# A change to a kernel

A Trainium2 kernel in raw Bass. Each change is traced through the code before it is run; then its result is given, and at the end why.

## The inputs

From the reference program:

~~~python
kernel_name = 'mk_conv_seq_d2_conv_nchw512_r2_df1198'
~~~

The reference program's inputs, by name, type and shape:

~~~text
x: float32 [4, 256, 32, 32]
L0_conv_wq: float32 [256, 256]
L0_conv_wk: float32 [256, 256]
L0_conv_wv: float32 [256, 256]
L0_conv_dw_kernel: float32 [768, 1, 5, 5]
L0_conv_pw_kernel: float32 [768, 8, 1, 1]
L0_conv_proj_kernel: float32 [256, 512, 1, 1]
L0_conv_bn_gamma: float32 [256]
L0_conv_bn_beta: float32 [256]
L0_conv_bn_mean: float32 [256]
L0_conv_bn_var: float32 [256]
L1_conv_f_w: float32 [256, 256]
L1_conv_f_b: float32 [256]
L1_conv_g_w: float32 [256, 256]
L1_conv_g_b: float32 [256]
L1_conv_h_w: float32 [256, 256]
L1_conv_h_b: float32 [256]
L1_conv_o_w: float32 [256, 256]
L1_conv_o_b: float32 [256]
~~~

## The kernel

This version passes the check below. Parts that the changes do not touch are left out, as marked.

~~~python
from contextlib import ExitStack
import numpy as np
import concourse.bass as bass
from concourse import mybir
ALU = mybir.AluOpType
ACT = mybir.ActivationFunctionType
AX = mybir.AxisListType
F32 = mybir.dt.float32
F32R = mybir.dt.float32r
P = 128
B = 4
C = 256
SIDE = 32
N = SIDE * SIDE
CK = C // P
HALF = N // 2
NB = N // P
D = 8
HEADS = C // D
HPT = P // D
TILES = 3 * CK
TAPS = 5
PAD = TAPS // 2
ROW = SIDE + PAD
IMG = (SIDE + 2 * PAD) * ROW + PAD
IMG += -IMG % 4
KV0 = PAD * ROW
RB = -(-SIDE * ROW // P)
SCW = P + 1
SDW = P + HPT
ATT_EPS = 1e-15
BN_EPS = 1e-5
NORM_EPS = 1e-5
NTAPS = TAPS * TAPS
DVE_TILES = (2, 3, 0, 1)
POOL_TILES = (4, 5)
SHARED_TILE, SHARED_TAPS = 1, 10
KV_TILES = (2, 4, 5, 3)
Q_TILES = (0, 1)
DVE_SEQ = [(t, i) for t in DVE_TILES for i in range(SHARED_TAPS * (t == SHARED_TILE), NTAPS)]
DVE_TAPS = len(DVE_SEQ)
KV_TAPS = sum(t not in Q_TILES for t, _ in DVE_SEQ)
POOL_SEQ = [(t, i) for i in range(NTAPS) for t in POOL_TILES]
SHARED_AT = 24
for _i in range(SHARED_TAPS):
    POOL_SEQ.insert(SHARED_AT + 2 * _i, (SHARED_TILE, _i))
PRODUCTS = len(POOL_SEQ)
ADD_SEQ = [(t, i) for t, i in POOL_SEQ if i > 0]
POOL_ADDS = len(ADD_SEQ)
SHARED_ADDS = max(m for m, (t, _) in enumerate(ADD_SEQ) if t == SHARED_TILE) + 1
RSTD_AT = 21
CARRY = 17
TAPS_VALUES = 10
PRODUCTS_VALUES = 5
A_BANKS = 4
D_BANKS = 2
A_RAWKV, A_RAWQ, A_KVT, A_PWQ, A_PWKV, A_TR, A_HT = 2 * len(KV_TILES), 2 * len(Q_TILES), RB, 2 * CK, NB, 2 * CK, NB // 2
D_SC, D_OUT, D_PROJ, D_FG = 1, NB, 2 * CK, 4 * CK
A_FIRST = A_RAWKV + A_KVT + A_RAWQ + A_TR
A_BODY = A_FIRST + A_PWQ + A_PWKV + A_TR + A_HT
D_FIRST = D_SC + D_OUT
D_BODY = 2 * D_FIRST + D_PROJ + D_FG
def conv_seq_kernel(nc, x, wqkv, dw, pw, proj, bn, fgw, hw, ow, l1b, masks, out):
    with ExitStack() as ctx:
        def sb(name, shape, dt=F32):
            return ctx.enter_context(nc.sbuf_tensor(name, shape, dt))
        def sem(name):
            return ctx.enter_context(nc.semaphore(name))
# ... lines 69 to 72 left out
        conv = sb("conv", [P, TILES, N])
# ... lines 74 to 78 left out
        oc = sb("oc", [P, 4, N])
        x1 = sb("x1", [P, CK, N])
# ... lines 81 to 90 left out
        dw_sb = sb("dw_sb", [P, TILES, NTAPS])
# ... lines 92 to 96 left out
        ident = mask_sb[:, 0:P]
# ... lines 98 to 119 left out
        ps = ctx.enter_context(nc.psum_tensor("ps", [P, 8, 512], F32))
        acc = ps[:, 6:8, :].rearrange("p a n -> p (a n)").rearrange("p (y x) -> p y x", x=SIDE)
        w_loaded = sem("w_loaded")
# ... lines 123 to 126 left out
        prep_dve = sem("prep_dve")
        prep_pe = sem("prep_pe")
        prep_pool = sem("prep_pool")
        hi_ready = sem("hi_ready")
        lo_ready = sem("lo_ready")
        a_full = sem("a_full")
        a_free = sem("a_free")
        d_full = sem("d_full")
        d_free = sem("d_free")
        conv_dve = sem("conv_dve")
        prod_ready = sem("prod_ready")
        conv_pool = sem("conv_pool")
# ... lines 139 to 155 left out
        STEPS_OUT = 2 * NB
        STEPS_BODY = 2 * STEPS_OUT + 2 * CK
        PREP_STEPS = 4
        def a_base(b):
            return A_FIRST + A_BODY * b
        def d_base(b):
            return D_FIRST + D_BODY * b
        def a_offsets(with_next):
            o, at = {}, 0
            for name, n in (("pwkv", A_PWKV), ("raw_kv", A_RAWKV * with_next), ("kvt", A_KVT * with_next),
                            ("pwq", A_PWQ), ("raw_q", A_RAWQ * with_next), ("tr_pw", A_TR), ("tr_raw", A_TR * with_next), ("ht", A_HT)):
                o[name] = at
                at += n
            return o
        def d_offsets(with_next):
            o, at = {}, 0
            for name, n in (("sc_pw", D_SC), ("out_pw", D_OUT), ("sc_raw", D_SC * with_next),
                            ("out_raw", D_OUT * with_next), ("proj", D_PROJ), ("fg", D_FG)):
                o[name] = at
                at += n
            return o
        FIRST_A = {"raw_kv": 0, "kvt": A_RAWKV, "raw_q": A_RAWKV + A_KVT, "tr_raw": A_RAWKV + A_KVT + A_RAWQ}
        FIRST_D = {"sc_raw": 0, "out_raw": D_SC}
        def a_bank(slot):
            return ps[:, slot % A_BANKS, :]
        def d_bank(slot):
            return ps[:, 4 + slot % D_BANKS, :]
        def tap_view(t, i):
            o = i // TAPS * ROW + i % TAPS
            return raw[:, t, o:o + SIDE * ROW].rearrange("p (y x) -> p y x", x=ROW)[:, :, 0:SIDE]
        block = ctx.enter_context(nc.Block())
        @block.sync
        def _(sp):
            def load_x(b):
                sp.dma_start(x_in[:], x[b]).then_inc(x_loaded, 16)
            def load_residual(b):
                sp.dma_start(x1[:], x[b]).then_inc(res_loaded, 16)
# ... lines 193 to 209 left out
            sp.dma_start(fg_st, fgw).then_inc(w_loaded, 16)
            sp.dma_start(hw_st, hw).then_inc(w_loaded, 16)
            sp.dma_start(ow_st, ow).then_inc(w_loaded, 16)
            sp.dma_start(pw_sb[:], pw).then_inc(w_loaded, 16)
            sp.dma_start(proj_sb[:], proj).then_inc(w_loaded, 16)
            load_residual(0)
            sp.wait_ge(lo_ready, 2)
            load_x(1)
            with sp.Fori(0, B - 2) as b:
                body(b, True, True)
            body(B - 2, True, False)
            body(B - 1, False, False)
        @block.tensor
        def _(pe):
            def wait_slot(free, count, banks):
                if not isinstance(count, int) or count >= banks:
                    pe.wait_ge(free, count - banks + 1)
# ... lines 227 to 234 left out
            def raw_qkv(b, base, slot, tiles):
                for u in range(2 * len(tiles)):
                    t, h = tiles[u // 2], u % 2
                    if u < 2:
                        pe.wait_ge(lo_ready, 2 * b + h + 1)
                    wait_slot(a_free, base + u, A_BANKS)
                    cols = slice(h * HALF, (h + 1) * HALF)
                    split_product(a_bank(slot + u), [
                        (wqkv_hi[:, k, t * P:(t + 1) * P], wqkv_lo[:, k, t * P:(t + 1) * P],
                         hi[:, k, cols], lo[:, k, cols]) for k in range(CK)]).then_inc(a_full, 1)
            def kv_transposes(b, base, slot, raw_done):
                pe.wait_ge(a_free, raw_done)
                for j in range(A_KVT):
                    wait_slot(a_free, base + j, A_BANKS)
                    n = min(P, IMG - KV0 - j * P)
                    for t in range(CK, TILES):
                        c0 = (t - CK) * P
                        mm = pe.transpose(a_bank(slot + j)[0:n, c0:c0 + P],
                                          raw[:, t, KV0 + j * P:KV0 + j * P + n], ident)
                    mm.then_inc(a_full, 1)
            def scores(base, slot, kv_done, blocks):
                pe.wait_ge(a_free, kv_done)
                wait_slot(d_free, base, D_BANKS)
                dst = d_bank(slot)
                for h in range(CK):
                    for j in range(blocks):
                        mm = pe.matmul(dst[:, h * C:h * C + SCW], kt[:, j, h * P:(h + 1) * P],
                                       vt[:, j, h, 0:SCW], start=(j == 0), stop=(j == blocks - 1))
                mm.then_inc(d_full, 1)
# ... lines 264 to 273 left out
            def out_transposes(base, slot, out_done):
                for u in range(A_TR):
                    t, h = u // 2, u % 2
                    pe.wait_ge(d_free, out_done)
                    wait_slot(a_free, base + u, A_BANKS)
                    for i in range(4):
                        mm = pe.transpose(a_bank(slot + u)[:, i * P:(i + 1) * P],
                                          ot[:, 4 * h + i, t * P:(t + 1) * P], ident)
                    mm.then_inc(a_full, 1)
# ... lines 283 to 306 left out
            def values(b, q):
                pe.wait_ge(t_free, 16 * b + 8 * (q + 1))
                for c in range(CK):
                    for j in range(NB):
                        mm = pe.matmul(ps[:, 4 + c, :], ht[:, j, c * P:(c + 1) * P], pt[:, j, :],
                                       start=(j == 0), stop=(j == NB - 1))
                    mm.then_inc(pv_full, 1)
            def body(b, with_next):
                ao, do = a_offsets(with_next), d_offsets(with_next)
                a0, d0 = a_base(b), d_base(b)
                pe.wait_ge(conv_dve, DVE_TAPS * b + KV_TAPS)
                pe.wait_ge(conv_pool, POOL_ADDS * (b + 1))
                for j in range(A_PWKV):
                    u = ao["pwkv"] + j
                    wait_slot(a_free, a0 + u, A_BANKS)
                    for t in range(CK, TILES):
                        c0 = (t - CK) * P
# ... lines 324 to 328 left out
                scores(d0, 0, a0 + ao["pwkv"] + A_PWKV, NB)
                if with_next:
                    kv_transposes(b + 1, a0 + ao["kvt"], ao["kvt"], a0 + ao["kvt"])
                pe.wait_ge(conv_dve, DVE_TAPS * (b + 1))
                for i in range(A_PWQ):
                    t, h = i // 2, i % 2
                    u = ao["pwq"] + i
                    wait_slot(a_free, a0 + u, A_BANKS)
                    pe.matmul(a_bank(u), pw_sb[:, t, :], conv[:, t, h * HALF:(h + 1) * HALF],
                              start=True, stop=True).then_inc(a_full, 1)
# ... lines 339 to 397 left out
            mm.then_inc(prep_pe, 1)
            pe.wait_ge(prep_dve, 2)
            raw_qkv(0, 0, 0, KV_TILES)
            kv_transposes(0, FIRST_A["kvt"], FIRST_A["kvt"], A_RAWKV)
            raw_qkv(0, FIRST_A["raw_q"], FIRST_A["raw_q"], Q_TILES)
            scores(FIRST_D["sc_raw"], 0, FIRST_A["kvt"] + A_KVT, RB)
            outputs(FIRST_D["out_raw"], FIRST_D["out_raw"], FIRST_A["raw_q"] + A_RAWQ)
            out_transposes(FIRST_A["tr_raw"], FIRST_A["tr_raw"], D_FIRST)
            pe.wait_ge(a_free, A_FIRST)
            with pe.Fori(0, B - 1) as b:
                body(b, True)
            body(B - 1, False)
        @block.scalar
        def _(act):
            def split_x(b):
                act.wait_ge(x_loaded, 16 * (b + 1))
                for h in range(2):
                    cols = slice(h * HALF, (h + 1) * HALF)
                    act.activation(hi[:, :, cols], x_in[:, :, cols], ACT.Copy).then_inc(hi_ready, 1)
            def raw_qkv(base, slot, tiles, products):
                for u in range(2 * len(tiles)):
# ... lines 419 to 424 left out
                    act.copy(raw_img[:, t, y0:y0 + SIDE // 2, PAD:PAD + SIDE],
                             src.rearrange("p (y x) -> p y x", x=SIDE)).then_inc(a_free, 1)
                    products(u)
            def conv_products(b, images, used, first, last):
                for n in range(first, min(last, PRODUCTS)):
                    t, i = POOL_SEQ[n]
                    if n == 0 or (t == SHARED_TILE and i == 0):
                        act.wait_ge(a_free, images[t in Q_TILES])
                    if i == 0:
                        if used is not None:
                            act.wait_ge(a_full, used[t in Q_TILES])
                        dst = conv[:, t, :]
                    else:
                        m = ADD_SEQ.index((t, i))
                        if m >= 2:
                            act.wait_ge(conv_pool, POOL_ADDS * b + m - 1)
                        dst = prod[:, m % 2, :]
                    act.activation(dst.rearrange("p (y x) -> p y x", x=SIDE), tap_view(t, i), ACT.Copy,
                                   scale=dw_sb[:, t, i:i + 1]).then_inc(prod_ready, 1)
            def keys_values(base, slot, units, used, products):
                if used is not None:
                    act.wait_ge(d_full, used)
                for j in range(units):
                    act.wait_ge(a_full, base + j + 1)
                    src = a_bank(slot + j)
                    act.activation(kt[:, j, :], src[:, 0:C], ACT.Relu)
                    act.copy(vt[:, j, :, 0:P], src[:, C:2 * C].rearrange("p (h d) -> p h d", h=CK)).then_inc(a_free, 1)
                    products(j)
            def out_transposes(base, slot, o0, products):
                for u in range(A_TR):
                    t, h = u // 2, u % 2
                    act.wait_ge(a_full, base + u + 1)
                    act.copy(oc[:, o0 + t, h * HALF:(h + 1) * HALF], a_bank(slot + u)).then_inc(a_free, 1)
                    products(u)
            def none(u):
                pass
            def body(b, with_next):
                ao, do = a_offsets(with_next), d_offsets(with_next)
                a0, d0 = a_base(b), d_base(b)
                done = [0]
                def products(n):
                    if with_next:
                        conv_products(b + 1, (a0 + ao["kvt"], a0 + ao["raw_q"] + A_RAWQ),
                                      (a0 + ao["raw_kv"], a0 + ao["pwq"] + A_PWQ), done[0], done[0] + n)
                        done[0] += n
                def every(k):
                    return lambda u: products(1) if u % k == k - 1 else None
                if with_next:
                    split_x(b + 1)
                keys_values(a0 + ao["pwkv"], ao["pwkv"], A_PWKV, None, none)
                if with_next:
                    act.wait_ge(conv_dve, DVE_TAPS * b + KV_TAPS)
                    act.wait_ge(conv_pool, POOL_ADDS * (b + 1))
                    raw_qkv(a0 + ao["raw_kv"], ao["raw_kv"], KV_TILES, none)
                    products(2)
                    keys_values(a0 + ao["kvt"], ao["kvt"], A_KVT, d0 + do["sc_pw"] + D_SC, every(2))
                for i in range(A_PWQ):
                    t, h = i // 2, i % 2
                    u = ao["pwq"] + i
                    act.wait_ge(a_full, a0 + u + 1)
                    act.activation(qp[:, t, h * HALF:(h + 1) * HALF], a_bank(u), ACT.Relu).then_inc(a_free, 1)
                act.wait_ge(res_loaded, 16 * (b + 1))
                for k in range(CK):
                    mm = act.activation(x1[:, k, :], x1[:, k, :], ACT.Identity, bias=bn_shift[:, k:k + 1])
                mm.then_inc(res_biased, 1)
                if with_next:
                    products(2)
                    act.wait_ge(conv_dve, DVE_TAPS * (b + 1))
                    raw_qkv(a0 + ao["raw_q"], ao["raw_q"], Q_TILES, every(1))
                out_transposes(a0 + ao["tr_pw"], ao["tr_pw"], CK, every(2))
                products(8)
                if with_next:
                    act.wait_ge(d_full, d0 + do["proj"] + D_PROJ)
                    out_transposes(a0 + ao["tr_raw"], ao["tr_raw"], 0, every(1))
                for u in range(A_HT):
                    s = ao["ht"] + u
                    act.wait_ge(a_full, a0 + s + 1)
                    act.copy(ht[:, 2 * u:2 * u + 2, :],
                             a_bank(s).rearrange("p (i c) -> p i c", i=2)).then_inc(a_free, 1)
                    if u % 2:
                        products(1)
                for c in range(CK):
                    act.wait_ge(norm_ready, CK * b + c + 1)
                    act.activation(hi[:, c, :], nf[:, c, :], ACT.Copy).then_inc(norm_hi, 1)
                for u in range(D_FG):
                    w, c, h = u // 4, (u // 2) % 2, u % 2
                    act.wait_ge(d_full, d0 + do["fg"] + u + 1)
                    act.activation((f_hi, g_hi)[w][:, c, h * HALF:(h + 1) * HALF], d_bank(do["fg"] + u),
                                   ACT.Identity, bias=(f_b, g_b)[w][:, c:c + 1]).then_inc(fg_hi_ready, 1)
                    if u % 4 == 3:
                        products(1)
                def exps(i):
                    act.wait_ge(max_ready, 8 * b + i + 1)
                    if i >= 2:
                        act.wait_ge(t_full, 16 * b + 2 * (i - 2) + 2)
                    pair = 2 * (i % 2)
                    act.activation(qp[:, i % 2, :], ps[:, pair:pair + 2, :].rearrange("p a n -> p (a n)"), ACT.Exp,
                                   bias=neg_max[:, i:i + 1], accum_out=row_sum[:, i:i + 1]).then_inc(exp_done, 1)
                def normalise(i):
                    act.wait_ge(exp_done, 8 * b + i + 1)
                    act.wait_ge(rcp_ready, 8 * b + i + 1)
                    act.mul(qp[:, i % 2, :], qp[:, i % 2, :], row_rcp[:, i:i + 1]).then_inc(p_ready, 1)
# ... lines 527 to 533 left out
                                 ps[:, 4 + u, :].rearrange("p (j q) -> p j q", j=4)).then_inc(t_free, 1)
                for i in range(NB + 2):
                    if i == NB // 2 + 2:
                        products(PRODUCTS_VALUES)
                    if i < NB:
                        exps(i)
                        products(i % 2)
                    if 1 <= i <= NB:
                        normalise(i - 1)
                    if i >= 2:
# ... lines 544 to 550 left out
            act.wait_ge(prep_pe, 1)
            act.copy(oh_w[:], ps[:, 6, :].rearrange("p (k m) -> p k m", k=CK)).then_inc(prep_act, 1)
            act.wait_ge(prep_pool, 1)
            raw_qkv(0, 0, KV_TILES, none)
            act.wait_ge(prep_dve, 2)
            conv_products(0, (A_RAWKV, None), None, 0, 2)
            done = [2]
            def products(u):
                conv_products(0, (None, FIRST_A["raw_q"] + A_RAWQ), None, done[0], done[0] + 1)
                done[0] += 1
            keys_values(FIRST_A["kvt"], FIRST_A["kvt"], A_KVT, None, products)
            raw_qkv(FIRST_A["raw_q"], FIRST_A["raw_q"], Q_TILES, products)
            out_transposes(FIRST_A["tr_raw"], FIRST_A["tr_raw"], 0, products)
            conv_products(0, (None, FIRST_A["raw_q"] + A_RAWQ), None, done[0], PRODUCTS)
            act.wait_ge(prep_dve, 3)
            with act.Fori(0, B - 1) as b:
                body(b, True)
            body(B - 1, False)
        @block.vector
        def _(dve):
            def tap(dst, t, i, before=acc):
                w = dw_sb[:, t, i:i + 1]
                if i == 0:
                    return dve.tensor_scalar(dst, tap_view(t, i), w, None, ALU.mult)
                return dve.scalar_tensor_tensor(dst, tap_view(t, i), w, before, ALU.mult, ALU.add)
            def images(kv0, q0):
                return lambda t: (q0 + 2 * (Q_TILES.index(t) + 1) if t in Q_TILES
                                  else kv0 + 2 * (KV_TILES.index(t) + 1))
            def conv_taps(b, made, used, first, last):
                for n in range(first, min(last, DVE_TAPS)):
                    t, i = DVE_SEQ[n]
                    if n == 0 or DVE_SEQ[n - 1][0] != t:
                        dve.wait_ge(a_free, made(t))
                    if n > 0 or not isinstance(b, int):
                        dve.wait_ge(conv_dve, DVE_TAPS * b + n)
                    final = conv[:, t, :].rearrange("p (y x) -> p y x", x=SIDE)
                    if t == SHARED_TILE and i == SHARED_TAPS:
                        dve.wait_ge(conv_pool, POOL_ADDS * b + SHARED_ADDS)
                        tap(acc, t, i, final).then_inc(conv_dve, 1)
                        continue
                    if i == NTAPS - 1 and used is not None:
                        dve.wait_ge(a_full, used[t in Q_TILES])
                    tap(final if i == NTAPS - 1 else acc, t, i).then_inc(conv_dve, 1)
                return last
            def split_x(b):
                for h in range(2):
                    dve.wait_ge(hi_ready, 2 * b + h + 1)
                    cols = slice(h * HALF, (h + 1) * HALF)
                    dve.tensor_tensor(lo[:, :, cols], x_in[:, :, cols], hi[:, :, cols].bitcast(F32),
                                      ALU.subtract).then_inc(lo_ready, 1)
            def scores(base, slot):
                dve.wait_ge(d_full, base + 1)
                src = d_bank(slot)
                for h in range(CK):
                    num0, den0 = (HPT, 0) if h == 0 else (0, P)
                    dve.tensor_tensor(sd[:, h, num0:num0 + P], src[:, h * C:h * C + P], mask_blk, ALU.mult)
                    op = dve.tensor_scalar(sd[:, h, den0:den0 + HPT], mask_head, src[:, h * C + P:h * C + P + 1], None,
                                           ALU.mult)
                op.then_inc(d_free, 1)
# ... lines 610 to 626 left out
            def body(b, with_next):
# ... lines 628 to 631 left out
                def taps(n):
                    if with_next:
                        last = min(done[0] + n, DVE_TAPS - CARRY)
                        conv_taps(b + 1, images(a0 + ao["raw_kv"], a0 + ao["raw_q"]),
                                  (a0 + ao["raw_kv"], a0 + ao["pwq"] + A_PWQ), done[0], last)
                        done[0] = last
                if with_next:
                    split_x(b + 1)
                conv_taps(b, lambda t: a0, (a0, a0), DVE_TAPS - CARRY, DVE_TAPS)
                scores(d0, 0)
                taps(6)
                outputs(d0 + do["out_pw"], do["out_pw"], s0, None, lambda n: None)
                if with_next:
                    taps(8)
                    scores(d0 + do["sc_raw"], do["sc_raw"])
                    taps(2)
                    outputs(d0 + do["out_raw"], do["out_raw"], s0 + STEPS_OUT,
                            a0 + ao["tr_pw"] + A_TR, lambda n: None)
                    taps(3)
                st = s0 + (2 if with_next else 1) * STEPS_OUT
                dve.wait_ge(res_biased, b + 1)
                def statistics(c):
                    dve.wait_ge(d_free, d0 + do["proj"] + 2 * (c + 1))
                    for h in range(2):
                        op = dve.bn_stats(stats[:, c, h, :], x1[:, c, h * HALF:(h + 1) * HALF])
                    op.then_inc(dve_step, 1)
                    dve.wait_ge(dve_step, st + 2 * c + 1)
                    taps(1)
                    dve.bn_aggr(mv[:, c, :], stats[:, c, :, :]).then_inc(dve_step, 1)
                    dve.wait_ge(dve_step, st + 2 * c + 2)
                    dve.tensor_scalar(stat_ve[:, c:c + 1], mv[:, c, 1:2], NORM_EPS, None, ALU.add).then_inc(var_ready, 1)
                def normalise(c):
                    dve.wait_ge(rstd_ready, CK * b + c + 1)
                    dve.tensor_scalar(nf[:, c, :], x1[:, c, :], mv[:, c, 0:1], stat_rstd[:, c:c + 1],
                                      ALU.subtract, ALU.mult).then_inc(norm_ready, 1)
                for u in range(D_PROJ):
                    c, h = u // 2, u % 2
                    cols = slice(h * HALF, (h + 1) * HALF)
                    dve.wait_ge(d_full, d0 + do["proj"] + u + 1)
                    dve.scalar_tensor_tensor(x1[:, c, cols], d_bank(do["proj"] + u), bn_scale[:, c:c + 1],
                                             x1[:, c, cols], ALU.mult, ALU.add).then_inc(d_free, 1)
                    if u != 3:
                        taps(2)
                    if u == 2:
                        statistics(0)
                statistics(1)
                normalise(0)
                taps(1)
                normalise(1)
                for c in range(CK):
                    dve.wait_ge(norm_hi, CK * b + c + 1)
# ... lines 683 to 685 left out
                for u in range(D_FG):
# ... lines 687 to 689 left out
                    dve.scalar_tensor_tensor((f_lo, g_lo)[w][:, c, cols], d_bank(do["fg"] + u),
                                             (f_b, g_b)[w][:, c:c + 1], (f_hi, g_hi)[w][:, c, cols].bitcast(F32),
                                             ALU.add, ALU.subtract).then_inc(d_free, 1)
                    taps(1)
                def final(q, taps_between):
                    cols = slice(q * HALF, (q + 1) * HALF)
                    for c in range(CK):
                        if c == 1:
                            taps(taps_between)
                        dve.wait_ge(pv_full, 4 * b + 2 * q + c + 1)
                        dve.scalar_tensor_tensor(x1[:, c, cols], ps[:, 4 + c, :], oh_b[:, c:c + 1], x1[:, c, cols],
                                                 ALU.add, ALU.add).then_inc(pv_free, 1)
                for i in range(NB + 1):
# ... lines 703 to 707 left out
                    if i >= 1:
                        dve.wait_ge(exp_done, 8 * b + i)
                        dve.reciprocal(row_rcp[:, i - 1:i], row_sum[:, i - 1:i]).then_inc(rcp_ready, 1)
                        taps(2 + i % 2 if i != NB // 2 + 2 else TAPS_VALUES)
                    if i == NB // 2 + 2:
                        final(0, 0)
                taps(8)
                final(1, 5)
                taps(DVE_TAPS)
            def head_dens(src):
                groups = src[:, 0:CK * SDW].rearrange("p (c g) -> p c g", g=HPT)
                return groups[:, 0:CK * SDW // HPT:CK * SDW // HPT - 1, :]
# ... lines 720 to 735 left out
            dve.tensor_tensor(oh_b, ps[:, 7, 0:CK], o_b, ALU.add).then_inc(dve_step, 1)
            dve.wait_ge(dve_step, 4)
            dve.wait_ge(prep_act, 3)
            conv_taps(0, images(0, FIRST_A["raw_q"]), None, 0, 12)
            scores(FIRST_D["sc_raw"], 0)
            outputs(FIRST_D["out_raw"], FIRST_D["out_raw"], PREP_STEPS, None, lambda n: None)
            conv_taps(0, images(0, FIRST_A["raw_q"]), None, 12, DVE_TAPS - CARRY)
            with dve.Fori(0, B - 1) as b:
                body(b, True)
            body(B - 1, False)
        @block.gpsimd
        def _(pool):
            def rstd(b, c):
                pool.wait_ge(var_ready, CK * b + c + 1)
                pool.tensor_tensor(stat_rstd[:, c:c + 1], stat_ve[:, c:c + 1], minus_half[:, c:c + 1],
                                   ALU.pow).then_inc(rstd_ready, 1)
            def conv_adds(b, first, last):
                for m in range(first, last):
                    t, i = ADD_SEQ[m]
                    pool.wait_ge(prod_ready, PRODUCTS * b + POOL_SEQ.index((t, i)) + 1)
                    if i >= 2:
                        pool.wait_ge(conv_pool, POOL_ADDS * b + ADD_SEQ.index((t, i - 1)) + 1)
                    pool.tensor_tensor(conv[:, t, :], conv[:, t, :], prod[:, m % 2, :], ALU.add).then_inc(conv_pool, 1)
            pool.memset(raw[:], 0.0).then_inc(prep_pool, 1)
            pool.wait_ge(dve_step, 1)
            pool.tensor_tensor(bn_tmp, bn_ve, minus_half, ALU.pow).then_inc(prep_pool, 1)
            conv_adds(0, 0, POOL_ADDS)
            with pool.Fori(0, B - 1) as b:
                conv_adds(b + 1, 0, RSTD_AT)
                rstd(b, 0)
                conv_adds(b + 1, RSTD_AT, RSTD_AT + 1)
                rstd(b, 1)
                conv_adds(b + 1, RSTD_AT + 1, POOL_ADDS)
            rstd(B - 1, 0)
            rstd(B - 1, 1)
def _partitioned(a, rows):
    return np.ascontiguousarray(np.moveaxis(a.reshape(rows, P, *a.shape[1:]), 0, 1))
def kernel(x, L0_conv_wq, L0_conv_wk, L0_conv_wv, L0_conv_dw_kernel, L0_conv_pw_kernel, L0_conv_proj_kernel,
# ... lines 774 to 806 left out
    ins = [nc.dram_tensor(n, v.shape, mybir.dt.from_np(v.dtype), kind="ExternalInput").ap() for n, v in arrays.items()]
    out = nc.dram_tensor("out_dram", (B, P, CK, N), F32, kind="ExternalOutput").ap()
# ... lines 809 to 814 left out
~~~

## The check

Each version is built for the chip and then run in the instruction-level simulator with its race detector on. The run must end, and the outputs must be finite and agree with the reference within bounds. A version can fail by a data race, a semaphore race, a deadlock, NaN or inf, wrong values, a read of memory that it has not written, or a refusal by the build. The simulator fills memory that was never written with NaN and refuses most reads of bytes that still belong to an earlier tile.

## Change 1, to the kernel above

~~~diff
--- before.py
+++ after.py
@@ -37,27 +37,51 @@
 SHARED_TILE, SHARED_TAPS = 1, 10
 KV_TILES = (2, 4, 5, 3)
 Q_TILES = (0, 1)
-DVE_SEQ = [(t, i) for t in DVE_TILES for i in range(SHARED_TAPS * (t == SHARED_TILE), NTAPS)]
-DVE_TAPS = len(DVE_SEQ)
+PE_TILE, PE_SHARED_TILE, PE_SHARED_TAPS = 5, 0, 11
+PE_TAPS = [(PE_TILE, i) for i in range(NTAPS)] + [(PE_SHARED_TILE, i) for i in range(PE_SHARED_TAPS)]
+SHARED_AT = 24
+CARRY = 17
+def pool_order(taps):
+    own = [(t, i) for i in range(NTAPS) for t in POOL_TILES]
+    for i in range(SHARED_TAPS):
+        own.insert(SHARED_AT + 2 * i, (SHARED_TILE, i))
+    return [tap for tap in own if tap in taps]
+ALL_TAPS = [(t, i) for t in range(TILES) for i in range(NTAPS)]
+POOL_SEQ = pool_order(ALL_TAPS)
+FIRST_POOL_SEQ = pool_order([tap for tap in ALL_TAPS if tap not in PE_TAPS])
+DVE_SEQ = [(t, i) for t in DVE_TILES for i in range(NTAPS) if (t, i) not in POOL_SEQ]
+DVE_TAPS, PRODUCTS = len(DVE_SEQ), len(POOL_SEQ)
 KV_TAPS = sum(t not in Q_TILES for t, _ in DVE_SEQ)
-POOL_SEQ = [(t, i) for i in range(NTAPS) for t in POOL_TILES]
-SHARED_AT = 24
-for _i in range(SHARED_TAPS):
-    POOL_SEQ.insert(SHARED_AT + 2 * _i, (SHARED_TILE, _i))
-PRODUCTS = len(POOL_SEQ)
-ADD_SEQ = [(t, i) for t, i in POOL_SEQ if i > 0]
+ADD_SEQ = [tap for tap in POOL_SEQ if tap[1] > 0]
+FIRST_ADD_SEQ = [tap for tap in FIRST_POOL_SEQ if tap[1] > 0]
 POOL_ADDS = len(ADD_SEQ)
-SHARED_ADDS = max(m for m, (t, _) in enumerate(ADD_SEQ) if t == SHARED_TILE) + 1
-RSTD_AT = 21
-CARRY = 17
-TAPS_VALUES = 10
-PRODUCTS_VALUES = 5
+TAPS_SCORES_PW, TAPS_OUTPUTS_PW, TAPS_SCORES_RAW, TAPS_OUTPUTS_RAW = 6, 8, 2, 3
+TAPS_PROJ = (2, 2, 2)
+TAPS_STATS, TAPS_NORM = (1, 1), (0, 0)
+TAPS_FG = (1, 1, 1, 1, 1, 1, 1, 1)
+TAPS_ATT = (0, 3, 2, 3, 2, 3, 10, 3, 2)
+TAPS_FINAL = (8, 5)
+PRODUCTS_KVT = (2, 1, 0, 1, 0, 1, 0, 1, 0)
+PRODUCTS_PWQ = 2
+PRODUCTS_RAWQ = (1, 1, 1, 1)
+PRODUCTS_TR = (0, 1, 0, 1)
+PRODUCTS_PROJ = 8
+PRODUCTS_TR_RAW = (1, 1, 1, 1)
+PRODUCTS_HT = (0, 1, 0, 1)
+PRODUCTS_FG = (0, 0, 0, 1, 0, 0, 0, 1)
+PRODUCTS_ATT = (1, 2, 1, 2, 1, 2, 6, 2, 1, 1)
+RSTD_AT = (21, 22)
+FIRST_TAPS = 40
+FIRST_PRODUCTS_RAWQ = (0, 1, 0, 1)
+FIRST_PRODUCTS_CONV = (18, 0, 4)
+FIRST_PRODUCTS_TR = (1, 1, 1, 1)
 A_BANKS = 4
 D_BANKS = 2
 A_RAWKV, A_RAWQ, A_KVT, A_PWQ, A_PWKV, A_TR, A_HT = 2 * len(KV_TILES), 2 * len(Q_TILES), RB, 2 * CK, NB, 2 * CK, NB // 2
 D_SC, D_OUT, D_PROJ, D_FG = 1, NB, 2 * CK, 4 * CK
-A_FIRST = A_RAWKV + A_KVT + A_RAWQ + A_TR
-A_BODY = A_FIRST + A_PWQ + A_PWKV + A_TR + A_HT
+A_CONV = 2
+A_FIRST = A_RAWKV + A_KVT + A_RAWQ + A_CONV + A_TR + A_CONV
+A_BODY = A_RAWKV + A_KVT + A_RAWQ + A_TR + A_PWQ + A_PWKV + A_TR + A_HT
 D_FIRST = D_SC + D_OUT
 D_BODY = 2 * D_FIRST + D_PROJ + D_FG
 def conv_seq_kernel(nc, x, wqkv, dw, pw, proj, bn, fgw, hw, ow, l1b, masks, out):
@@ -160,6 +184,16 @@
             return A_FIRST + A_BODY * b
         def d_base(b):
             return D_FIRST + D_BODY * b
+        def dve_count(b, n):
+            return DVE_TAPS * b + n
+        def product_count(b, n):
+            if isinstance(b, int) and b == 0:
+                return sum(tap in FIRST_POOL_SEQ for tap in POOL_SEQ[:n])
+            return PRODUCTS * b - (PRODUCTS - len(FIRST_POOL_SEQ)) + n
+        def add_count(b, n):
+            if isinstance(b, int) and b == 0:
+                return sum(tap in FIRST_ADD_SEQ for tap in ADD_SEQ[:n])
+            return POOL_ADDS * b - (POOL_ADDS - len(FIRST_ADD_SEQ)) + n
         def a_offsets(with_next):
             o, at = {}, 0
             for name, n in (("pwkv", A_PWKV), ("raw_kv", A_RAWKV * with_next), ("kvt", A_KVT * with_next),
@@ -174,7 +208,8 @@
                 o[name] = at
                 at += n
             return o
-        FIRST_A = {"raw_kv": 0, "kvt": A_RAWKV, "raw_q": A_RAWKV + A_KVT, "tr_raw": A_RAWKV + A_KVT + A_RAWQ}
+        FIRST_A = {"raw_kv": 0, "kvt": A_RAWKV, "raw_q": A_RAWKV + A_KVT, "conv": A_RAWKV + A_KVT + A_RAWQ,
+                   "tr_raw": A_RAWKV + A_KVT + A_RAWQ + A_CONV, "conv_shared": A_FIRST - A_CONV}
         FIRST_D = {"sc_raw": 0, "out_raw": D_SC}
         def a_bank(slot):
             return ps[:, slot % A_BANKS, :]
@@ -183,6 +218,12 @@
         def tap_view(t, i):
             o = i // TAPS * ROW + i % TAPS
             return raw[:, t, o:o + SIDE * ROW].rearrange("p (y x) -> p y x", x=ROW)[:, :, 0:SIDE]
+        def diagonal(t, i):
+            n = PE_TAPS.index((t, i))
+            for buffer in (conv[:, PE_SHARED_TILE, :], oc[:, 2, :], oc[:, 3, :], x1[:, 0, :], x1[:, 1, :]):
+                if n < N // P:
+                    return buffer[:, n * P:(n + 1) * P]
+                n -= N // P
         block = ctx.enter_context(nc.Block())
         @block.sync
         def _(sp):
@@ -212,9 +253,10 @@
             sp.dma_start(ow_st, ow).then_inc(w_loaded, 16)
             sp.dma_start(pw_sb[:], pw).then_inc(w_loaded, 16)
             sp.dma_start(proj_sb[:], proj).then_inc(w_loaded, 16)
-            load_residual(0)
             sp.wait_ge(lo_ready, 2)
             load_x(1)
+            sp.wait_ge(a_free, A_FIRST)
+            load_residual(0)
             with sp.Fori(0, B - 2) as b:
                 body(b, True, True)
             body(B - 2, True, False)
@@ -251,6 +293,14 @@
                         c0 = (t - CK) * P
                         mm = pe.transpose(a_bank(slot + j)[0:n, c0:c0 + P],
                                           raw[:, t, KV0 + j * P:KV0 + j * P + n], ident)
+                    mm.then_inc(a_full, 1)
+            def diagonal_conv(base, slot, t, taps):
+                for h in range(A_CONV):
+                    wait_slot(a_free, base + h, A_BANKS)
+                    for i in range(taps):
+                        mm = pe.matmul(a_bank(slot + h).rearrange("p (y x) -> p y x", x=SIDE), diagonal(t, i),
+                                       tap_view(t, i)[:, h * SIDE // 2:(h + 1) * SIDE // 2, :],
+                                       start=(i == 0), stop=(i == taps - 1))
                     mm.then_inc(a_full, 1)
             def scores(base, slot, kv_done, blocks):
                 pe.wait_ge(a_free, kv_done)
@@ -314,8 +364,8 @@
             def body(b, with_next):
                 ao, do = a_offsets(with_next), d_offsets(with_next)
                 a0, d0 = a_base(b), d_base(b)
-                pe.wait_ge(conv_dve, DVE_TAPS * b + KV_TAPS)
-                pe.wait_ge(conv_pool, POOL_ADDS * (b + 1))
+                pe.wait_ge(conv_dve, dve_count(b, KV_TAPS))
+                pe.wait_ge(conv_pool, add_count(b, POOL_ADDS))
                 for j in range(A_PWKV):
                     u = ao["pwkv"] + j
                     wait_slot(a_free, a0 + u, A_BANKS)
@@ -329,7 +379,7 @@
                 scores(d0, 0, a0 + ao["pwkv"] + A_PWKV, NB)
                 if with_next:
                     kv_transposes(b + 1, a0 + ao["kvt"], ao["kvt"], a0 + ao["kvt"])
-                pe.wait_ge(conv_dve, DVE_TAPS * (b + 1))
+                pe.wait_ge(conv_dve, dve_count(b, DVE_TAPS))
                 for i in range(A_PWQ):
                     t, h = i // 2, i % 2
                     u = ao["pwq"] + i
@@ -400,9 +450,13 @@
             raw_qkv(0, 0, 0, KV_TILES)
             kv_transposes(0, FIRST_A["kvt"], FIRST_A["kvt"], A_RAWKV)
             raw_qkv(0, FIRST_A["raw_q"], FIRST_A["raw_q"], Q_TILES)
+            pe.wait_ge(a_free, FIRST_A["raw_q"] + A_RAWQ)
+            pe.wait_ge(prep_pool, 3)
+            diagonal_conv(FIRST_A["conv"], FIRST_A["conv"], PE_TILE, NTAPS)
             scores(FIRST_D["sc_raw"], 0, FIRST_A["kvt"] + A_KVT, RB)
             outputs(FIRST_D["out_raw"], FIRST_D["out_raw"], FIRST_A["raw_q"] + A_RAWQ)
             out_transposes(FIRST_A["tr_raw"], FIRST_A["tr_raw"], D_FIRST)
+            diagonal_conv(FIRST_A["conv_shared"], FIRST_A["conv_shared"], PE_SHARED_TILE, PE_SHARED_TAPS)
             pe.wait_ge(a_free, A_FIRST)
             with pe.Fori(0, B - 1) as b:
                 body(b, True)
@@ -426,8 +480,10 @@
                              src.rearrange("p (y x) -> p y x", x=SIDE)).then_inc(a_free, 1)
                     products(u)
             def conv_products(b, images, used, first, last):
-                for n in range(first, min(last, PRODUCTS)):
-                    t, i = POOL_SEQ[n]
+                batch_0 = isinstance(b, int) and b == 0
+                seq, adds = (FIRST_POOL_SEQ, FIRST_ADD_SEQ) if batch_0 else (POOL_SEQ, ADD_SEQ)
+                for n in range(first, min(last, len(seq))):
+                    t, i = seq[n]
                     if n == 0 or (t == SHARED_TILE and i == 0):
                         act.wait_ge(a_free, images[t in Q_TILES])
                     if i == 0:
@@ -435,9 +491,9 @@
                             act.wait_ge(a_full, used[t in Q_TILES])
                         dst = conv[:, t, :]
                     else:
-                        m = ADD_SEQ.index((t, i))
+                        m = adds.index((t, i))
                         if m >= 2:
-                            act.wait_ge(conv_pool, POOL_ADDS * b + m - 1)
+                            act.wait_ge(conv_pool, m - 1 if batch_0 else add_count(b, m - 1))
                         dst = prod[:, m % 2, :]
                     act.activation(dst.rearrange("p (y x) -> p y x", x=SIDE), tap_view(t, i), ACT.Copy,
                                    scale=dw_sb[:, t, i:i + 1]).then_inc(prod_ready, 1)
@@ -458,6 +514,10 @@
                     products(u)
             def none(u):
                 pass
+            def diagonal_conv(base, slot, t):
+                for h in range(A_CONV):
+                    act.wait_ge(a_full, base + h + 1)
+                    act.copy(conv[:, t, h * HALF:(h + 1) * HALF], a_bank(slot + h)).then_inc(a_free, 1)
             def body(b, with_next):
                 ao, do = a_offsets(with_next), d_offsets(with_next)
                 a0, d0 = a_base(b), d_base(b)
@@ -467,17 +527,16 @@
                         conv_products(b + 1, (a0 + ao["kvt"], a0 + ao["raw_q"] + A_RAWQ),
                                       (a0 + ao["raw_kv"], a0 + ao["pwq"] + A_PWQ), done[0], done[0] + n)
                         done[0] += n
-                def every(k):
-                    return lambda u: products(1) if u % k == k - 1 else None
+                def spread(counts):
+                    return lambda u: products(counts[u])
                 if with_next:
                     split_x(b + 1)
                 keys_values(a0 + ao["pwkv"], ao["pwkv"], A_PWKV, None, none)
                 if with_next:
-                    act.wait_ge(conv_dve, DVE_TAPS * b + KV_TAPS)
-                    act.wait_ge(conv_pool, POOL_ADDS * (b + 1))
+                    act.wait_ge(conv_dve, dve_count(b, KV_TAPS))
+                    act.wait_ge(conv_pool, add_count(b, POOL_ADDS))
                     raw_qkv(a0 + ao["raw_kv"], ao["raw_kv"], KV_TILES, none)
-                    products(2)
-                    keys_values(a0 + ao["kvt"], ao["kvt"], A_KVT, d0 + do["sc_pw"] + D_SC, every(2))
+                    keys_values(a0 + ao["kvt"], ao["kvt"], A_KVT, d0 + do["sc_pw"] + D_SC, spread(PRODUCTS_KVT))
                 for i in range(A_PWQ):
                     t, h = i // 2, i % 2
                     u = ao["pwq"] + i
@@ -488,21 +547,20 @@
                     mm = act.activation(x1[:, k, :], x1[:, k, :], ACT.Identity, bias=bn_shift[:, k:k + 1])
                 mm.then_inc(res_biased, 1)
                 if with_next:
-                    products(2)
-                    act.wait_ge(conv_dve, DVE_TAPS * (b + 1))
-                    raw_qkv(a0 + ao["raw_q"], ao["raw_q"], Q_TILES, every(1))
-                out_transposes(a0 + ao["tr_pw"], ao["tr_pw"], CK, every(2))
-                products(8)
+                    products(PRODUCTS_PWQ)
+                    act.wait_ge(conv_dve, dve_count(b, DVE_TAPS))
+                    raw_qkv(a0 + ao["raw_q"], ao["raw_q"], Q_TILES, spread(PRODUCTS_RAWQ))
+                out_transposes(a0 + ao["tr_pw"], ao["tr_pw"], CK, spread(PRODUCTS_TR))
+                products(PRODUCTS_PROJ)
                 if with_next:
                     act.wait_ge(d_full, d0 + do["proj"] + D_PROJ)
-                    out_transposes(a0 + ao["tr_raw"], ao["tr_raw"], 0, every(1))
+                    out_transposes(a0 + ao["tr_raw"], ao["tr_raw"], 0, spread(PRODUCTS_TR_RAW))
                 for u in range(A_HT):
                     s = ao["ht"] + u
                     act.wait_ge(a_full, a0 + s + 1)
                     act.copy(ht[:, 2 * u:2 * u + 2, :],
                              a_bank(s).rearrange("p (i c) -> p i c", i=2)).then_inc(a_free, 1)
-                    if u % 2:
-                        products(1)
+                    products(PRODUCTS_HT[u])
                 for c in range(CK):
                     act.wait_ge(norm_ready, CK * b + c + 1)
                     act.activation(hi[:, c, :], nf[:, c, :], ACT.Copy).then_inc(norm_hi, 1)
@@ -511,8 +569,7 @@
                     act.wait_ge(d_full, d0 + do["fg"] + u + 1)
                     act.activation((f_hi, g_hi)[w][:, c, h * HALF:(h + 1) * HALF], d_bank(do["fg"] + u),
                                    ACT.Identity, bias=(f_b, g_b)[w][:, c:c + 1]).then_inc(fg_hi_ready, 1)
-                    if u % 4 == 3:
-                        products(1)
+                    products(PRODUCTS_FG[u])
                 def exps(i):
                     act.wait_ge(max_ready, 8 * b + i + 1)
                     if i >= 2:
@@ -534,10 +591,11 @@
                                  ps[:, 4 + u, :].rearrange("p (j q) -> p j q", j=4)).then_inc(t_free, 1)
                 for i in range(NB + 2):
                     if i == NB // 2 + 2:
-                        products(PRODUCTS_VALUES)
+                        products(PRODUCTS_ATT[i] - 1)
                     if i < NB:
                         exps(i)
-                        products(i % 2)
+                        if i != NB // 2 + 2:
+                            products(PRODUCTS_ATT[i] - 1)
                     if 1 <= i <= NB:
                         normalise(i - 1)
                     if i >= 2:
@@ -553,15 +611,20 @@
             act.wait_ge(prep_pool, 1)
             raw_qkv(0, 0, KV_TILES, none)
             act.wait_ge(prep_dve, 2)
-            conv_products(0, (A_RAWKV, None), None, 0, 2)
-            done = [2]
-            def products(u):
-                conv_products(0, (None, FIRST_A["raw_q"] + A_RAWQ), None, done[0], done[0] + 1)
-                done[0] += 1
-            keys_values(FIRST_A["kvt"], FIRST_A["kvt"], A_KVT, None, products)
-            raw_qkv(FIRST_A["raw_q"], FIRST_A["raw_q"], Q_TILES, products)
-            out_transposes(FIRST_A["tr_raw"], FIRST_A["tr_raw"], 0, products)
-            conv_products(0, (None, FIRST_A["raw_q"] + A_RAWQ), None, done[0], PRODUCTS)
+            done = [0]
+            def products(n):
+                conv_products(0, (A_RAWKV, FIRST_A["raw_q"] + A_RAWQ), None, done[0], done[0] + n)
+                done[0] += n
+            products(1)
+            keys_values(FIRST_A["kvt"], FIRST_A["kvt"], A_KVT, None, lambda u: products(1))
+            raw_qkv(FIRST_A["raw_q"], FIRST_A["raw_q"], Q_TILES, lambda u: products(FIRST_PRODUCTS_RAWQ[u]))
+            products(FIRST_PRODUCTS_CONV[0])
+            diagonal_conv(FIRST_A["conv"], FIRST_A["conv"], PE_TILE)
+            products(FIRST_PRODUCTS_CONV[1])
+            out_transposes(FIRST_A["tr_raw"], FIRST_A["tr_raw"], 0, lambda u: products(FIRST_PRODUCTS_TR[u]))
+            products(FIRST_PRODUCTS_CONV[2])
+            diagonal_conv(FIRST_A["conv_shared"], FIRST_A["conv_shared"], PE_SHARED_TILE)
+            products(PRODUCTS)
             act.wait_ge(prep_dve, 3)
             with act.Fori(0, B - 1) as b:
                 body(b, True)
@@ -577,21 +640,28 @@
                 return lambda t: (q0 + 2 * (Q_TILES.index(t) + 1) if t in Q_TILES
                                   else kv0 + 2 * (KV_TILES.index(t) + 1))
             def conv_taps(b, made, used, first, last):
-                for n in range(first, min(last, DVE_TAPS)):
+                batch_0 = isinstance(b, int) and b == 0
+                for n in range(first, last):
                     t, i = DVE_SEQ[n]
+                    if batch_0 and (t, i) in PE_TAPS:
+                        continue
                     if n == 0 or DVE_SEQ[n - 1][0] != t:
                         dve.wait_ge(a_free, made(t))
-                    if n > 0 or not isinstance(b, int):
-                        dve.wait_ge(conv_dve, DVE_TAPS * b + n)
+                    if n > 0 or not batch_0:
+                        skipped = PE_SHARED_TAPS if batch_0 and (t, i) == (PE_SHARED_TILE, PE_SHARED_TAPS) else 0
+                        dve.wait_ge(conv_dve, dve_count(b, n - skipped))
+                    if i == NTAPS - 1 and used is not None:
+                        dve.wait_ge(a_full, used[t in Q_TILES])
                     final = conv[:, t, :].rearrange("p (y x) -> p y x", x=SIDE)
                     if t == SHARED_TILE and i == SHARED_TAPS:
-                        dve.wait_ge(conv_pool, POOL_ADDS * b + SHARED_ADDS)
+                        adds = POOL_ADDS if last == DVE_TAPS else ADD_SEQ.index((t, i - 1)) + 1
+                        dve.wait_ge(conv_pool, add_count(b, adds))
                         tap(acc, t, i, final).then_inc(conv_dve, 1)
-                        continue
-                    if i == NTAPS - 1 and used is not None:
-                        dve.wait_ge(a_full, used[t in Q_TILES])
-                    tap(final if i == NTAPS - 1 else acc, t, i).then_inc(conv_dve, 1)
-                return last
+                    elif batch_0 and t == PE_SHARED_TILE and i == PE_SHARED_TAPS:
+                        dve.wait_ge(a_free, A_FIRST)
+                        tap(acc, t, i, final).then_inc(conv_dve, 1 + PE_SHARED_TAPS)
+                    else:
+                        tap(final if i == NTAPS - 1 else acc, t, i).then_inc(conv_dve, 1)
             def split_x(b):
                 for h in range(2):
                     dve.wait_ge(hi_ready, 2 * b + h + 1)
@@ -639,15 +709,15 @@
                     split_x(b + 1)
                 conv_taps(b, lambda t: a0, (a0, a0), DVE_TAPS - CARRY, DVE_TAPS)
                 scores(d0, 0)
-                taps(6)
+                taps(TAPS_SCORES_PW)
                 outputs(d0 + do["out_pw"], do["out_pw"], s0, None, lambda n: None)
                 if with_next:
-                    taps(8)
+                    taps(TAPS_OUTPUTS_PW)
                     scores(d0 + do["sc_raw"], do["sc_raw"])
-                    taps(2)
+                    taps(TAPS_SCORES_RAW)
                     outputs(d0 + do["out_raw"], do["out_raw"], s0 + STEPS_OUT,
                             a0 + ao["tr_pw"] + A_TR, lambda n: None)
-                    taps(3)
+                    taps(TAPS_OUTPUTS_RAW)
                 st = s0 + (2 if with_next else 1) * STEPS_OUT
                 dve.wait_ge(res_biased, b + 1)
                 def statistics(c):
@@ -656,7 +726,7 @@
                         op = dve.bn_stats(stats[:, c, h, :], x1[:, c, h * HALF:(h + 1) * HALF])
                     op.then_inc(dve_step, 1)
                     dve.wait_ge(dve_step, st + 2 * c + 1)
-                    taps(1)
+                    taps(TAPS_STATS[c])
                     dve.bn_aggr(mv[:, c, :], stats[:, c, :, :]).then_inc(dve_step, 1)
                     dve.wait_ge(dve_step, st + 2 * c + 2)
                     dve.tensor_scalar(stat_ve[:, c:c + 1], mv[:, c, 1:2], NORM_EPS, None, ALU.add).then_inc(var_ready, 1)
@@ -671,12 +741,13 @@
                     dve.scalar_tensor_tensor(x1[:, c, cols], d_bank(do["proj"] + u), bn_scale[:, c:c + 1],
                                              x1[:, c, cols], ALU.mult, ALU.add).then_inc(d_free, 1)
                     if u != 3:
-                        taps(2)
+                        taps(TAPS_PROJ[u])
                     if u == 2:
                         statistics(0)
                 statistics(1)
+                taps(TAPS_NORM[0])
                 normalise(0)
-                taps(1)
+                taps(TAPS_NORM[1])
                 normalise(1)
                 for c in range(CK):
                     dve.wait_ge(norm_hi, CK * b + c + 1)
@@ -690,7 +761,7 @@
                     dve.scalar_tensor_tensor((f_lo, g_lo)[w][:, c, cols], d_bank(do["fg"] + u),
                                              (f_b, g_b)[w][:, c:c + 1], (f_hi, g_hi)[w][:, c, cols].bitcast(F32),
                                              ALU.add, ALU.subtract).then_inc(d_free, 1)
-                    taps(1)
+                    taps(TAPS_FG[u])
                 def final(q, taps_between):
                     cols = slice(q * HALF, (q + 1) * HALF)
                     for c in range(CK):
@@ -708,11 +779,11 @@
                     if i >= 1:
                         dve.wait_ge(exp_done, 8 * b + i)
                         dve.reciprocal(row_rcp[:, i - 1:i], row_sum[:, i - 1:i]).then_inc(rcp_ready, 1)
-                        taps(2 + i % 2 if i != NB // 2 + 2 else TAPS_VALUES)
+                        taps(TAPS_ATT[i])
                     if i == NB // 2 + 2:
                         final(0, 0)
-                taps(8)
-                final(1, 5)
+                taps(TAPS_FINAL[0])
+                final(1, TAPS_FINAL[1])
                 taps(DVE_TAPS)
             def head_dens(src):
                 groups = src[:, 0:CK * SDW].rearrange("p (c g) -> p c g", g=HPT)
@@ -736,10 +807,10 @@
             dve.tensor_tensor(oh_b, ps[:, 7, 0:CK], o_b, ALU.add).then_inc(dve_step, 1)
             dve.wait_ge(dve_step, 4)
             dve.wait_ge(prep_act, 3)
-            conv_taps(0, images(0, FIRST_A["raw_q"]), None, 0, 12)
+            conv_taps(0, images(0, FIRST_A["raw_q"]), None, 0, FIRST_TAPS)
             scores(FIRST_D["sc_raw"], 0)
             outputs(FIRST_D["out_raw"], FIRST_D["out_raw"], PREP_STEPS, None, lambda n: None)
-            conv_taps(0, images(0, FIRST_A["raw_q"]), None, 12, DVE_TAPS - CARRY)
+            conv_taps(0, images(0, FIRST_A["raw_q"]), None, FIRST_TAPS, DVE_TAPS - CARRY)
             with dve.Fori(0, B - 1) as b:
                 body(b, True)
             body(B - 1, False)
@@ -750,22 +821,31 @@
                 pool.tensor_tensor(stat_rstd[:, c:c + 1], stat_ve[:, c:c + 1], minus_half[:, c:c + 1],
                                    ALU.pow).then_inc(rstd_ready, 1)
             def conv_adds(b, first, last):
-                for m in range(first, last):
-                    t, i = ADD_SEQ[m]
-                    pool.wait_ge(prod_ready, PRODUCTS * b + POOL_SEQ.index((t, i)) + 1)
+                batch_0 = isinstance(b, int) and b == 0
+                seq, adds = (FIRST_POOL_SEQ, FIRST_ADD_SEQ) if batch_0 else (POOL_SEQ, ADD_SEQ)
+                for m in range(first, min(last, len(adds))):
+                    t, i = adds[m]
+                    n = seq.index((t, i)) + 1
+                    pool.wait_ge(prod_ready, n if batch_0 else product_count(b, n))
                     if i >= 2:
-                        pool.wait_ge(conv_pool, POOL_ADDS * b + ADD_SEQ.index((t, i - 1)) + 1)
+                        before = adds.index((t, i - 1)) + 1
+                        pool.wait_ge(conv_pool, before if batch_0 else add_count(b, before))
                     pool.tensor_tensor(conv[:, t, :], conv[:, t, :], prod[:, m % 2, :], ALU.add).then_inc(conv_pool, 1)
             pool.memset(raw[:], 0.0).then_inc(prep_pool, 1)
             pool.wait_ge(dve_step, 1)
             pool.tensor_tensor(bn_tmp, bn_ve, minus_half, ALU.pow).then_inc(prep_pool, 1)
+            pool.wait_ge(w_loaded, 160)
+            pool.wait_ge(prep_dve, 2)
+            for t, i in PE_TAPS:
+                op = pool.tensor_scalar(diagonal(t, i), ident, dw_sb[:, t, i:i + 1], None, ALU.mult)
+            op.then_inc(prep_pool, 1)
             conv_adds(0, 0, POOL_ADDS)
             with pool.Fori(0, B - 1) as b:
-                conv_adds(b + 1, 0, RSTD_AT)
+                conv_adds(b + 1, 0, RSTD_AT[0])
                 rstd(b, 0)
-                conv_adds(b + 1, RSTD_AT, RSTD_AT + 1)
+                conv_adds(b + 1, RSTD_AT[0], RSTD_AT[1])
                 rstd(b, 1)
-                conv_adds(b + 1, RSTD_AT + 1, POOL_ADDS)
+                conv_adds(b + 1, RSTD_AT[1], POOL_ADDS)
             rstd(B - 1, 0)
             rstd(B - 1, 1)
 def _partitioned(a, rows):
~~~

### Trace

1. The diff, hunk by hunk.
- Constants: PE_TAPS (25 taps of tile 5, 11 of tile 0), FIRST_POOL_SEQ, count tables, A_CONV, new A_FIRST.
- dve_count, product_count and add_count: thresholds for conv_dve, prod_ready and conv_pool.
- FIRST_A: slots for "conv" and "conv_shared".
- diagonal(): 128-column pieces of conv tile 0, oc 2 and 3, x1 0 and 1.
- SP: load_residual(0) moves behind a_free >= A_FIRST.
- PE: diagonal_conv twice in the prologue; body thresholds.
- ACT: batch 0 product order, tables, four bank-to-conv copies.
- DVE: skipped taps, an increment of 12, FIRST_TAPS 40, tables.
- Pool: 36 tensor_scalar writes, prep_pool 3, batch 0 add order.

2. Sizes. RB = ceil(32*34/128) = 9. A_FIRST = 8+9+4+2+4+2 = 29. A_BODY = 8+9+4+4+4+8+4+4 = 45, the old 25+20. DVE_SEQ is 25+25+25+15 = 90, KV_TAPS 50, PRODUCTS 60, POOL_ADDS 24+24+9 = 57. FIRST_POOL_SEQ is 25+10 = 35, FIRST_ADD_SEQ 24+9 = 33. diagonal() has 5*8 = 40 pieces for 36 taps, so it never returns None.

3. Do PE slots and ACT slots agree? PE prologue: raw_kv 0-7, kvt 8-16, raw_q 17-20, conv 21-22 (banks 1, 2), tr_raw 23-26, conv_shared 27-28 (banks 3, 0). ACT takes the same order. Slot 21 needs a_free >= 18, which frees slot 17 in bank 1. Slot 27 needs 24, which frees slot 23 in bank 3. PE drains to a_free 29 before the loop, so the restart at slot 0 is clean.

4. Are the diagonals written before they are read? Pool waits `w_loaded, 160` and `prep_dve, 2`, and its last tensor_scalar increments prep_pool to 3; PE waits for 3. The Trainium skill says a GpSimd instruction completes only when all eight cores have signalled, and each core serves its own partitions in turn, so the last completion covers the earlier 35. Five w_loaded DMAs are printed, the others are left out; ten weight inputs would give 160.

5. Are the diagonals overwritten too early? conv tile 0 holds indices 0-7, all tile 5 taps. Its next writer is ACT's shared copy after a_full 28, later than the tile 5 matmuls. oc 2 and 3 hold 8-23; ACT writes them in the body. x1 holds 24-35, read until slot 28; load_residual(0) waits a_free 29. ACT's batch 0 products touch tiles 4 and 1 only.

6. Do older owners of those bytes still need them when Pool writes? x1 was formerly DMA-loaded without any preparation wait, so it was free. ACT formerly wrote conv after prep_dve 2, the wait Pool uses; tile 0 itself is inferred. oc 2 and 3 were first written in the body, after prep_dve 3, and the definitions of `fg_st` and its fellows are left out. Nothing printed puts staging in oc; this remains an unseen risk.

7. Is the matmul legal and right? Stationary is diag(w) in F32 [128,128], moving is `tap_view(t, i)` rows 16h to 16h+15, 16*32 = 512 columns, one bank. start at i=0 clears the bits and later taps accumulate. diag.T @ raw gives w[p]*raw[p]. PE has waited a_free 21, so all images are written, and the halo memset precedes them through prep_pool 1.

8. DVE batch 0. n = 0..39 runs tile 2 and 15 taps of tile 3, then scores and outputs. n = 40..49 finishes tile 3; n = 50..60 are skipped. n = 61 waits conv_dve 61-11 = 50, the value reached, and a_free 29. It takes conv tile 0 as `before` and adds 12, giving 62; n = 62 waits 62. n = 72 leaves 73. The body's carry starts at dve_count(b, 73) = 73 for b=0. The skipped `made` wait is covered by a_free 29.

9. Is an increment of 12 legal on a compute instruction? The Trainium skill lists compute semaphores as incrementing by 1. That may be the usual form or a limit; the printed code holds no builder check. The increment is the only one pending, and no wait asks for 51 to 61. Some build risk remains.

10. Does the prologue form a cycle? DVE at n = 61 needs ACT's shared copies. Those need PE slots 27-28, which follow out_transposes on d_free 9. DVE's outputs give that before n = 61. ACT's products wait on Pool adds, which wait on Pool's diagonals, which need DVE preparation only as far as prep_dve 2 and dve_step 1. SP issues load_x(1) before its new wait. No printed edge closes a cycle.

11. ACT product counts in batch 0: 1 + 9 = 10, raw_q adds 2 to 12, CONV[0] reaches 30, TR 34, CONV[2] the 35th. `done` becomes 38, so the last call is empty. FIRST_POOL_SEQ[12] is (1, 0), and it comes after all four raw_q images, so its wait for a_free 21 is already met. Pool uses the same `adds` indices for prod[m % 2]; ACT waits m-1, so add m-2 has released the slot.

12. Batch transition. prod_ready ends at 35; product_count(1, n) = 60-25+n = 35+n. conv_pool ends at 33; add_count(1, n) = 57-24+n = 33+n. For the loop register at 0, add_count(b, 57) = -24+57 = 33. ACT waits for 33 before products of batch 1 reuse prod 0 and 1. The total is right even if the intermediate is negative.

13. Does PE see conv tile 5 and tile 0 in body 0? It waits a_free 29, which covers ACT's tile 5 copy, and conv_dve 90 before tile 0 and 1. ACT's raw writes for batch 1 follow its own a_full 29, so PE's raw reads are over.

14. Steady-state tables. PRODUCTS_KVT sums to 6, as 2+4 did; ATT minus 1 gives 0,1,0,1,0,1,5,1, as before. TAPS_ATT matches 2 + i % 2 and 10 at i=6. TAPS_NORM drops one tap, which the taps inside final(1, TAPS_FINAL[1]) make up to 73. The shared tap, n = 75, runs only in the carry, where the stronger wait for all adds of batch b is met by Pool's previous iteration without help from this DVE body.

15. Weighing. No certain fault appears. The riskiest new access is Pool's write into oc and x1 with PE's reads; prep_pool 3 and `sp.wait_ge(a_free, A_FIRST)` close the printed side. The residue is an unseen alias of oc 2-3, the w_loaded total, and the increment of 12. The forecast is a pass.

Verdict before the run: it passes the check (chance of passing: 77 in 100).

### Result

The version passed the check.

## Why change 1 passed

A near version failed with a data race:

~~~text
RaceCondition: Single-core race (core 0)
READ(conv) without proper synchronization with prior op WRITE(conv) which is DVE instruction #90, but this READ is only synchronized with DVE instructions through #80.
[cut]
~~~

From that version to this one:

~~~diff
--- before.py
+++ after.py
@@ -51,5 +51,4 @@
 FIRST_POOL_SEQ = pool_order([tap for tap in ALL_TAPS if tap not in PE_TAPS])
 DVE_SEQ = [(t, i) for t in DVE_TILES for i in range(NTAPS) if (t, i) not in POOL_SEQ]
-FIRST_DVE_SEQ = [tap for tap in DVE_SEQ if tap not in PE_TAPS]
 DVE_TAPS, PRODUCTS = len(DVE_SEQ), len(POOL_SEQ)
 KV_TAPS = sum(t not in Q_TILES for t, _ in DVE_SEQ)
@@ -187,7 +186,5 @@
             return D_FIRST + D_BODY * b
         def dve_count(b, n):
-            if isinstance(b, int) and b == 0:
-                return sum(tap in FIRST_DVE_SEQ for tap in DVE_SEQ[:n])
-            return DVE_TAPS * b - (DVE_TAPS - len(FIRST_DVE_SEQ)) + n
+            return DVE_TAPS * b + n
         def product_count(b, n):
             if isinstance(b, int) and b == 0:
@@ -652,14 +649,16 @@
                         dve.wait_ge(a_free, made(t))
                     if n > 0 or not batch_0:
-                        dve.wait_ge(conv_dve, dve_count(b, n))
+                        skipped = PE_SHARED_TAPS if batch_0 and (t, i) == (PE_SHARED_TILE, PE_SHARED_TAPS) else 0
+                        dve.wait_ge(conv_dve, dve_count(b, n - skipped))
                     if i == NTAPS - 1 and used is not None:
                         dve.wait_ge(a_full, used[t in Q_TILES])
                     final = conv[:, t, :].rearrange("p (y x) -> p y x", x=SIDE)
                     if t == SHARED_TILE and i == SHARED_TAPS:
-                        dve.wait_ge(conv_pool, add_count(b, ADD_SEQ.index((t, i - 1)) + 1))
+                        adds = POOL_ADDS if last == DVE_TAPS else ADD_SEQ.index((t, i - 1)) + 1
+                        dve.wait_ge(conv_pool, add_count(b, adds))
                         tap(acc, t, i, final).then_inc(conv_dve, 1)
                     elif batch_0 and t == PE_SHARED_TILE and i == PE_SHARED_TAPS:
                         dve.wait_ge(a_free, A_FIRST)
-                        tap(acc, t, i, final).then_inc(conv_dve, 1)
+                        tap(acc, t, i, final).then_inc(conv_dve, 1 + PE_SHARED_TAPS)
                     else:
                         tap(final if i == NTAPS - 1 else acc, t, i).then_inc(conv_dve, 1)
~~~

The risk is a count formula used with a loop register. Batch 0's carried work runs in `Fori` at b = 0, so `isinstance(b, int)` is false and one fixed offset must serve every threshold.

In the near version the loop form of `dve_count(b, n)` was 90b - 11 + n, since `FIRST_DVE_SEQ` has 79 taps. At b = 0 the wait for `KV_TAPS` becomes 39. But the 11 skipped taps belong to tile 0 and come after the 50 KV taps, so tile 3's last tap, which writes `conv`, makes the count 50. The message fits: the first 40 taps are followed by scores and outputs, then ten taps, the last being DVE #90. Being ordered through #80 matches a reader that knows only the outputs, likely PE's key/value matmul after its `d_free` wait.

Here `return DVE_TAPS * b + n` gives 50, and `.then_inc(conv_dve, 1 + PE_SHARED_TAPS)` moves 50 to 62, so later counts also fit.

`add_count` keeps its offset: at b = 0 the shared tap's old wait would be 40 - 24 = 16, while batch 0 needs 25 adds. `adds = POOL_ADDS if last == DVE_TAPS` makes it 33, all of them. That wait's failure was not run alone. The rule, that a wait must imply the exact write, comes from the message and the code.

The trace in hindsight. The forecast was right. Step 8 decided it: the count goes 50, then 62, then 73. With step 9's remark that no wait asks for 51 to 61 it closes most of the risk, but no step checks PE's and ACT's body 0 wait for `KV_TAPS` = 50, the place the near version broke; step 13 names only 90.

Step 14 is false for b = 0: "met by Pool's previous iteration". The prologue's `conv_adds(0, 0, POOL_ADDS)` meets it with 33 adds, and the step misses why 16 would be too few against 25.

Steps 4 and 6 rested on left-out lines: the 160 total and the earlier owners of x1 and oc. The pass settles for the check the increment of 12, the alias doubt and the `w_loaded` total, but nothing about the chip.

To carry over. When a first batch skips work and later counts carry one fixed offset, evaluate each wait at loop register 0, especially thresholds that fall before all skipped items have been passed. Padding the skipped count with one larger increment, where the skipped items are consecutive and no wait asks for a count inside the padded range, or waiting for the batch's full total, where that total is met without help from the waiter, makes such thresholds exact or safe.
